# A change to a kernel

A Trainium2 kernel in raw Bass for eight cores. Each change is traced through the code before it is run; then its result is given, and at the end why.

## The inputs

The reference program's inputs, by name, type and shape, before any split over the cores:

~~~text
x: float32 [64, 64, 64, 32]
L0_conv_w1r: float32 [32, 32, 16, 16, 16]
L0_conv_w1i: float32 [32, 32, 16, 16, 16]
L0_conv_w2r: float32 [32, 32, 16, 16, 16]
L0_conv_w2i: float32 [32, 32, 16, 16, 16]
L0_conv_w3r: float32 [32, 32, 16, 16, 16]
L0_conv_w3i: float32 [32, 32, 16, 16, 16]
L0_conv_w4r: float32 [32, 32, 16, 16, 16]
L0_conv_w4i: float32 [32, 32, 16, 16, 16]
L1_conv_grid: float32 [12]
L1_conv_W: float32 [32, 8]
L2_conv_W: float32 [4, 3, 3, 32, 32]
L2_conv_b: float32 [4, 32]
L3_conv_W: float32 [32, 32, 32, 32]
~~~

## The kernel

This version passes the check below. Parts that the changes do not touch are left out, as marked.

~~~python
from contextlib import ExitStack
import concourse.bass as bass
from concourse import mybir
F32 = mybir.dt.float32
BF16 = mybir.dt.bfloat16
ALU = mybir.AluOpType
ACT = mybir.ActivationFunctionType
AX_X = mybir.AxisListType.X
D = H = W = 64
C = 32
G = 16
PAIR = 2
NP = D // PAIR
# ... lines 14 to 23 left out
KNOTS, BASES, ORDER = 12, 8, 3
# ... lines 25 to 39 left out
    def sem(self, name):
        return self.ctx.enter_context(self.nc.semaphore(f"{self.tag}_{name}"))
# ... lines 42 to 60 left out
        self.s_ms = pl.sem("s_ms")
        self.s_own = pl.sem("s_own")
        self.s_pm = pl.sem("s_pm")
        self.s_dev = pl.sem("s_dev")
        self.s_dev2 = pl.sem("s_dev2")
        self.s_sq = pl.sem("s_sq")
        self.s_pv = pl.sem("s_pv")
        self.s_vr = pl.sem("s_vr")
        self.s_ve = pl.sem("s_ve")
        self.s_rstd = pl.sem("s_rstd")
        self.s_mh = pl.sem("s_mh")
def row_stats_start(dve, st, i, x):
    for g in range(G):
        ins = dve.bn_stats(st.bn[:, g, :], x[:, g * 128:g * 128 + 128])
    ins.then_inc(st.s_bn, 1)
    dve.wait_ge(st.s_bn, i + 1)
    dve.tensor_tensor(st.ms[:, :], st.bn[:, :, 1], st.bn[:, :, 4], ALU.add).then_inc(st.s_ms, 1)
    dve.wait_ge(st.s_ms, i + 1)
    dve.tensor_tensor(st.own[:, :, :], st.ms[:].unsqueeze(2).broadcast_to([128, G, PAIR]),
                      st.var[:, :, 0].unsqueeze(1).broadcast_to([128, G, PAIR]), ALU.mult).then_inc(st.s_own, 1)
def row_stats_middle(dve, st, i):
    dve.wait_ge(st.s_pm, i + 1)
    dve.tensor_tensor(st.dev[:, :, :], st.bn[:, :, 1::3], st.pm.unsqueeze(2).broadcast_to([128, G, 2]),
                      ALU.subtract).then_inc(st.s_dev, 1)
    dve.wait_ge(st.s_dev, i + 1)
    dve.scalar_tensor_tensor(st.dev2[:, :, :], st.dev[:, :, :], float(W), st.dev[:, :, :],
                             ALU.mult, ALU.mult).then_inc(st.s_dev2, 1)
    dve.wait_ge(st.s_dev2, i + 1)
    dve.tensor_tensor(st.sq[:, :, :], st.dev2[:, :, :], st.bn[:, :, 2::3], ALU.add).then_inc(st.s_sq, 1)
def row_stats_end(dve, st, i, p):
    dve.wait_ge(st.s_pv, i + 1)
    dve.tensor_reduce(st.vr[:, :, :], st.pv.rearrange("p (d g c) -> p d g c", d=PAIR, c=2), AX_X,
                      ALU.add).then_inc(st.s_vr, 1)
    if later(i):
        dve.wait_ge(st.s_rstd, i - 1)
    dve.wait_ge(st.s_vr, i + 1)
    dve.tensor_scalar(st.ve[p][:, :, :], st.vr[:, :, :], EPS, None, ALU.add).then_inc(st.s_ve, 1)
    dve.wait_ge(st.s_ve, i + 1)
    dve.transpose(st.turned[p][:], st.ve[p][:].rearrange("q d g -> q (d g)")).then_inc(st.s_turn, 1)
def row_mean_tensor(pe, st, i):
    pe.wait_ge(st.s_ms, i + 1)
    pe.matmul(st.pm, st.avg[:, :], st.ms[:, :], start=True, stop=True).then_inc(st.s_pm, 1)
def row_variance_tensor(pe, st, i):
    pe.wait_ge(st.s_sq, i + 1)
    for d2 in range(PAIR):
        ins = pe.matmul(st.pv[:, d2 * 32:d2 * 32 + 32], st.var[:, d2, :],
                        st.sq[:, :, :].rearrange("p g c -> p (g c)"), start=True, stop=True)
    ins.then_inc(st.s_pv, 1)
def row_stats_root(pool, st, i, p):
    pool.wait_ge(st.s_turn, i + 1)
    pool.tensor_tensor(st.root[p][:], st.turned[p][:, 0:1], st.mhalf[:, 0, 0:1], ALU.pow).then_inc(st.s_rstd, 1)
class ForwardStats:
    def __init__(self, pl):
        self.bn = [pl.sb(f"bn{p}", [128, G, 6]) for p in range(2)]
        self.sums = pl.sb("sums", [128, 2, G])
        self.avg_in = pl.sem("avg_in")
        self.minus_mean = [pl.sb(f"minus_mean{p}", [128, G]) for p in range(2)]
        self.dev = pl.sb("dev", [128, G, 2])
        self.dev2 = pl.sb("dev2", [128, G, 2])
        self.sq2 = pl.sb("sq2", [128, G, 2])
        self.ve = pl.sb("ve", [128, 2, G])
        self.turned = [pl.sb(f"turned{p}", [128, PAIR * G]) for p in range(2)]
        self.root = [pl.sb(f"root{p}", [128, PAIR]) for p in range(4)]
        self.rstd = pl.sb("rstd", [128, PAIR, 2 * G])
        self.mhalf = pl.sb("mhalf", [128, PAIR])
        self.avg = pl.sb("avg", [128, 128])
        self.pmv = pl.ps("pmv")[:, 0:2 * G]
        self.s_bn, self.s_ms, self.s_pmv = pl.sem("s_bn"), pl.sem("s_ms"), pl.sem("s_pmv")
        self.s_mean, self.s_dev, self.s_dev2 = pl.sem("s_mean"), pl.sem("s_dev"), pl.sem("s_dev2")
        self.s_sq2, self.s_sq = pl.sem("s_sq2"), pl.sem("s_sq")
        self.s_ve, self.s_turn, self.s_root = pl.sem("s_ve"), pl.sem("s_turn"), pl.sem("s_root")
        self.s_rstd, self.s_mh = pl.sem("s_rstd"), pl.sem("s_mh")
class Layer0:
    QUARTER = NP // 4
    RING, EARLY = 5, 4
    FIRST = RING + 2
    PIECES = 4
    ZBUFS, MOVED = 4, 8
    def __init__(self, nc, ctx, once, weights):
        pl = Places(nc, ctx, "L0")
# ... lines 141 to 146 stand in the diff
        self.w_in = [pl.sem(f"w_in{p}") for p in range(self.FIRST)]
        self.fd, self.ed = pl.sb("fd", [128, 128]), pl.sb("ed", [128, 2, 128])
        self.diag = pl.sb("diag", [128, 8])
        self.tables_in = pl.sem("tables_in")
        self.z_out = [pl.sem(f"z_out{p}") for p in range(self.ZBUFS)]
        self.read = 0
    def read_back(self, eng, spectra_dram, lo, hi, cut=0, cuts=1):
        for p in range(self.ZBUFS):
            eng.wait_ge(self.z_out[p], 64 * ((hi + self.ZBUFS - 1 - p) // self.ZBUFS))
        quarter, width = lo // self.QUARTER, KW * 1024 // cuts
        rows = PAIR * (hi - lo)
        at, many = 0, 2 * rows
        eng.dma_start(self.modes[4 * at + quarter:4 * (at + many - 1) + quarter + 1:4, cut * width:(cut + 1) * width],
                      spectra_dram[quarter].rearrange("r d k s f -> (r d) (k s f)")
                      [at:at + many, cut * width:(cut + 1) * width]).then_inc(self.modes_in, 16)
        self.read += 1
    def row_of(self, image, ri):
        quarter, at = divmod(image, D // 4)
        return 4 * (ri * D // 4 + at) + quarter
    def all_in(self, eng):
        eng.wait_ge(self.modes_in, 16 * self.read)
# ... lines 168 to 175 stand in the diff
        turn, slot = divmod(half - self.FIRST, self.RING)
        return slot, (half - self.FIRST if turn == 0 else half - self.RING), turn + 2
    def weights_of(self, half):
        slot = self.place(half)[0]
        return self.once[slot - self.RING] if slot >= self.RING else self.w_buf[slot]
    def load_weights(self, eng, half):
        eng.dma_start(self.weights_of(half)[:, :], self.weights[half]).then_inc(self.w_in[self.place(half)[0]], 16)
    def load_piece(self, eng, half, piece):
        eng.dma_start(self.weights_of(half)[piece::self.PIECES], self.weights[half][piece::self.PIECES]
                      ).then_inc(self.w_in[self.place(half)[0]], 16)
    def loaded(self, half):
        slot, _, times = self.place(half)
        return self.w_in[slot], 16 * (self.PIECES + times - 1)
def phase_forward(nc, x, consts, spectra_dram, l0):
    with ExitStack() as ctx:
        pl = Places(nc, ctx, "A")
        BUFS = 5
        last, (once, turned) = l0.w_buf[l0.EARLY], l0.once
        X = [once[:, 0:ROW], once[:, ROW:2 * ROW], last[:, 0:ROW], last[:, ROW:2 * ROW], pl.sb("x4", [128, ROW])[:]]
        XN = [turned[:, p * ROW:(p + 1) * ROW] for p in range(2)]
        rows = [pl.sb(f"rows{p}", [128, G, 2, PAIR * KHP]) for p in range(2)]
        ZBUFS = l0.ZBUFS
        Z = [pl.sb(f"z{p}", [128, PAIR, KHP, 2, G // 2]) for p in range(ZBUFS)]
        fh = pl.sb("fh", [128, 2 * PAIR * KHP])
        fw = pl.sb("fw", [128, 2, 128])
        P_h = [pl.ps(f"ph{b}") for b in range(3)]
        P_z = [[pl.ps(f"pz{p}{half}") for half in range(2)] for p in range(2)]
        st = ForwardStats(pl)
        s_const = pl.sem("const")
        x_in = [pl.sem(f"x_in{p}") for p in range(BUFS)]
        z_out = l0.z_out
        s_xn = {"act": pl.sem("xn_act"), "pool": pl.sem("xn_pool")}
        s_h, s_rows, s_w, s_z = pl.sem("h"), pl.sem("rows"), pl.sem("w"), pl.sem("z")
        xv = x.rearrange("(n d) h w c -> n h d (w c)", d=PAIR)
        block = ctx.enter_context(nc.Block())
        STEPS = NP + 3
        BANKS = [(0, 6), (6, 11), (11, 16)]
        ON_ACT = 8
        PIECE_AT = {2 + 7 * i // 4: divmod(i, l0.PIECES) for i in range(l0.EARLY * l0.PIECES)}
        READ_AT = {hi + 4 + cut: (hi - l0.QUARTER, hi, cut) for hi in (8, 16, 24) for cut in range(4)}
        def store(eng, n, signs):
            p, (quarter, at) = n % ZBUFS, divmod(n, l0.QUARTER)
            eng.wait_ge(s_z, 2 * (n + 1))
            for sign in signs:
                for ri in range(2):
                    lo = sign * 64 + ri * 32
                    dst = spectra_dram[quarter, ri, at * PAIR:(at + 1) * PAIR, :, sign]
# ... lines 223 to 229 stand in the diff
                for d2 in range(PAIR):
                    row = l0.row_of(n * PAIR + d2, ri)
# ... lines 232 to 238 stand in the diff
                sp.dma_start(X[s % BUFS], xv[s]).then_inc(x_in[s % BUFS], 16)
            load(0)
            sp.dma_start(st.avg[:], consts["avg"]).then_inc(st.avg_in, 16)
            load(1)
            for dst, name in ((fh, "fh0"), (fw, "fw0")):
                sp.dma_start(dst[:], consts[name]).then_inc(s_const, 16)
            load(2)
            for s in range(STEPS):
                if s + 3 < NP:
                    if s + 3 >= BUFS:
                        for e in s_xn.values():
                            sp.wait_ge(e, s + 3 - BUFS + 1)
                    load(s + 3)
                if s == 4:
                    for dst, name in ((l0.fd, "fd0"), (l0.ed, "ed0"), (l0.diag, "diag8")):
                        sp.dma_start(dst[:], consts[name]).then_inc(l0.tables_in, 16)
                if NP - 2 <= s <= NP:
                    for e in s_xn.values():
                        sp.wait_ge(e, NP - 3)
                    for piece in ((0,), (1,), (2, 3))[s - NP + 2]:
                        l0.load_piece(sp, l0.EARLY, piece)
# ... lines 260 to 270 stand in the diff
                sp.wait_ge(e, NP)
            for piece in range(l0.PIECES):
                l0.load_piece(sp, l0.RING, piece)
            l0.moved_in(sp, NP - 2)
        @block.scalar
        def _(act):
            def keep_rows(n, b):
                lo, hi = BANKS[b]
                act.wait_ge(s_h, len(BANKS) * n + b + 1)
                if b == 0 and n >= 2:
                    act.wait_ge(s_w, n - 1)
                act.activation(rows[n % 2][:, lo:hi].rearrange("p g r n -> p (g r n)"),
                               P_h[b][:, 0:(hi - lo) * 2 * PAIR * KHP], ACT.Copy).then_inc(s_rows, 1)
            for s in range(NP + 1):
                if s >= 1:
                    keep_rows(s - 1, 0)
                if s < NP:
                    act.wait_ge(st.s_mean, s + 1)
                    if s >= 2:
                        act.wait_ge(s_h, len(BANKS) * (s - 1))
                    for g in range(ON_ACT):
                        ins = act.activation(XN[s % 2][:, g * 128:g * 128 + 128].rearrange("p (c w) -> p c w", c=2),
                                             X[s % BUFS].rearrange("p (w g c) -> p g c w", g=G, c=2)[:, g],
                                             ACT.Identity, bias=st.minus_mean[s % 2][:, g:g + 1])
                    ins.then_inc(s_xn["act"], 1)
# ... lines 296 to 303 stand in the diff
                pool.wait_ge(st.s_turn, n + 1)
                if n >= 4:
                    pool.wait_ge(st.s_rstd, PAIR * (n - 3))
                pool.tensor_tensor(st.root[n % 4][:], st.turned[n % 2][:, 0:PAIR], st.mhalf[:], ALU.pow).then_inc(st.s_root, 1)
            pool.memset(st.mhalf[:], -0.5).then_inc(st.s_mh, 1)
            pool.wait_ge(st.s_mh, 1)
            for n in range(NP):
                pool.wait_ge(st.s_mean, n + 1)
                if n >= 2:
                    pool.wait_ge(s_h, len(BANKS) * (n - 1))
                pool.tensor_tensor(XN[n % 2][:, ON_ACT * 128:].rearrange("p (g c w) -> p g c w", c=2, w=W),
                                   X[n % BUFS].rearrange("p (w g c) -> p g c w", g=G, c=2)[:, ON_ACT:],
                                   st.minus_mean[n % 2][:, ON_ACT:].unsqueeze(2).unsqueeze(3)
                                   .broadcast_to([128, G - ON_ACT, 2, W]), ALU.add).then_inc(s_xn["pool"], 1)
# ... lines 318 to 323 stand in the diff
                p = m % ZBUFS
                dve.wait_ge(st.s_root, m + 1)
                if m >= 1:
                    dve.wait_ge(s_z, 2 * m)
                for d2 in range(PAIR):
                    dve.transpose(st.rstd[:, d2], st.root[m % 4][:, d2:d2 + 1].broadcast_to([128, 2 * G])
                                  ).then_inc(st.s_rstd, 1)
                dve.wait_ge(st.s_rstd, PAIR * (m + 1))
                dve.wait_ge(s_w, m + 1)
                stored = len([n for n in range(min(m, NP - l0.MOVED)) if n % ZBUFS == p])
                if stored:
                    dve.wait_ge(z_out[p], 64 * stored)
                moved = len([n for n in range(NP - l0.MOVED, m) if n % ZBUFS == p])
                if moved:
                    dve.wait_ge(l0.moved[p], 16 * 8 * moved)
                for half in range(2):
                    dve.tensor_tensor(Z[p][:, :, :, half].rearrange("p d h g -> p g d h"),
                                      P_z[m % 2][half][:, 0:8 * PAIR * KHP].rearrange("p (g d h) -> p g d h", g=8, d=PAIR),
                                      st.rstd[:, :, half * 8:half * 8 + 8].rearrange("p d g -> p g d").unsqueeze(3)
                                      .broadcast_to([128, 8, PAIR, KHP]), ALU.mult).then_inc(s_z, 1)
            for s in range(STEPS):
                k, m = s - 1, s - 3
                if s < NP:
                    dve.wait_ge(x_in[s % BUFS], 16 * (s // BUFS + 1))
                    xg = X[s % BUFS].rearrange("p (w g c) -> p g w c", g=G, c=2)
                    for g in range(G):
                        ins = dve.bn_stats(st.bn[s % 2][:, g, :], xg[:, g])
                    ins.then_inc(st.s_bn, 1)
                    dve.wait_ge(st.s_bn, s + 1)
                    dve.tensor_tensor(st.sums[:, 0], st.bn[s % 2][:, :, 1], st.bn[s % 2][:, :, 4], ALU.add).then_inc(st.s_ms, 1)
                if m >= 0:
                    spectra(m)
                if s <= NP:
                    dve.wait_ge(st.s_pmv, s + 1)
                if s < NP:
                    dve.tensor_tensor(st.dev[:, :, :], st.bn[s % 2][:, :, 1::3], st.pmv[:, 0:G].unsqueeze(2).broadcast_to([128, G, 2]),
                                      ALU.subtract).then_inc(st.s_dev, 1)
                if 0 <= k < NP:
                    if k >= 1:
                        dve.wait_ge(st.s_turn, k)
                    dve.tensor_scalar(st.ve[:], st.pmv[:, G:2 * G].unsqueeze(1).broadcast_to([128, 2, G]), 1.0 / W, EPS,
                                      ALU.mult, ALU.add).then_inc(st.s_ve, 1)
                if s < NP:
                    dve.wait_ge(st.s_dev, s + 1)
                    dve.scalar_tensor_tensor(st.dev2[:, :, :], st.dev[:, :, :], float(W), st.dev[:, :, :],
                                             ALU.mult, ALU.mult).then_inc(st.s_dev2, 1)
                if 0 <= k < NP:
                    dve.wait_ge(st.s_ve, k + 1)
                    if k >= 2:
                        dve.wait_ge(st.s_root, k - 1)
                    dve.transpose(st.turned[k % 2][:], st.ve[:].rearrange("p a g -> p (a g)")).then_inc(st.s_turn, 1)
                if s < NP:
                    dve.wait_ge(st.s_dev2, s + 1)
                    dve.tensor_tensor(st.sq2[:, :, :], st.dev2[:, :, :], st.bn[s % 2][:, :, 2::3], ALU.add).then_inc(st.s_sq2, 1)
                    if s >= 2:
                        for e in s_xn.values():
                            dve.wait_ge(e, s - 1)
                    dve.tensor_scalar(st.minus_mean[s % 2][:, :], st.pmv[:, 0:G], -1.0, None, ALU.mult).then_inc(st.s_mean, 1)
                    dve.wait_ge(st.s_sq2, s + 1)
                    dve.tensor_tensor(st.sums[:, 1], st.sq2[:, :, 0], st.sq2[:, :, 1], ALU.add).then_inc(st.s_sq, 1)
        @block.tensor
        def _(pe):
            pe.wait_ge(st.avg_in, 16)
            def averages(s):
                lo, hi = (0 if s < NP else G), (2 * G if s >= 1 else G)
                if s < NP:
                    pe.wait_ge(st.s_ms, s + 1)
                if s >= 1:
                    pe.wait_ge(st.s_sq, s)
                    pe.wait_ge(st.s_mean, s)
                    pe.wait_ge(st.s_dev, s)
                if s >= 2:
                    pe.wait_ge(st.s_ve, s - 1)
                pe.matmul(st.pmv[:, lo:hi], st.avg[:, :], st.sums[:].rearrange("p a g -> p (a g)")[:, lo:hi],
                          start=True, stop=True).then_inc(st.s_pmv, 1)
            def over_h(n, b):
                if b == 0:
                    pe.wait_ge(s_xn["act"], n + 1)
                    pe.wait_ge(s_xn["pool"], n + 1)
                if n >= 1:
                    pe.wait_ge(s_rows, len(BANKS) * (n - 1) + b + 1)
                lo, hi = BANKS[b]
                width = 2 * PAIR * KHP
                for g in range(lo, hi):
                    ins = pe.matmul(P_h[b][:, (g - lo) * width:(g - lo + 1) * width], XN[n % 2][:, g * 128:g * 128 + 128],
# ... lines 409 to 419 left out
            for s in range(NP + 2):
                if s <= NP:
# ... lines 422 to 424 left out
                if 1 <= s <= NP:
# ... lines 426 to 428 left out
                if 1 <= s <= NP:
# ... lines 430 to 433 left out
        pl = Places(nc, ctx, "B")
# ... lines 435 to 593 left out
class LayerConstants:
    KG = KNOTS // 4
    def __init__(self, nc, ctx, while_made, consts, params):
        pl, tmp = Places(nc, ctx, "K", side="right"), Places(nc, while_made, "M", side="right")
# ... lines 598 to 682 left out
    def conv_bias(self, dve):
        self.own_channel(dve, self.bias)
        pairs = self.BT[:].rearrange("q (g e) -> q g e", e=2)
        self.link(dve, dve.tensor_reduce(self.both[:], pairs, AX_X, ALU.add))
        self.link(dve, dve.scalar_tensor_tensor(pairs, self.both[:].unsqueeze(2).broadcast_to([128, G, 2]), -0.5, pairs,
                                                ALU.mult, ALU.add))
        self.own_channel(dve, self.apart)
    def knot_products(self, dve):
# ... lines 691 to 693 left out
        def gap(a, b):
            lo = KNOTS * a + b
            return flat[:, lo:lo + (KNOTS + 1) * (BASES - 1) + 1:KNOTS + 1]
# ... lines 697 to 732 left out
def phase_images(nc, x, keep, conv3_w, images_dram, spectra3_dram, mixed_dram, out):
    with ExitStack() as ctx:
        pl = Places(nc, ctx, "C")
# ... lines 736 to 865 left out
        def copies(eng, i, lo, hi, at, cols, sem):
            for k, w4 in [divmod(n, 4) for n in range(lo, hi)]:
# ... lines 868 to 873 left out
        def store_z(eng, i, p, channels):
# ... lines 875 to 877 left out
            for c2 in channels:
                for ri in range(2):
                    lo = c2 * 64 + ri * 32
                    at = i % PART_PAIRS * PAIR * M3
                    eng.dma_start(spectra3_dram[i // PART_PAIRS, :, :, c2, ri, at:at + PAIR * M3],
                                  Z[p][lo:lo + 32]).then_inc(z_out[p], 16)
# ... lines 884 to 1281 left out
        def _(pe):
# ... lines 1283 to 1327 left out
            def conv(i, b):
                if b == 0:
                    pe.wait_ge(s_sg, 2 * i + 2)
                lo, bank = b * 512, block_bank("x3", i, b)
                blocks = range(max(4 * b - 1, 0), min(4 * b + 5, 16))
                for blk in blocks:
                    c0 = max((4 * blk - 1) * C, lo)
                    c1 = min((4 * blk + 5) * C, lo + 512)
                    off = (4 * blk - 1) * C
                    for dh in range(3):
                        ins = pe.matmul(bank[:, c0 - lo:c1 - lo], SG[:, blk, PAIR * dh:PAIR * dh + 128],
# ... lines 1339 to 1640 left out
~~~

## The check

Each version is built for the chip and then run in the instruction-level simulator with its race detector on. The run must end, and the outputs must be finite and agree with the reference within bounds. A version can fail by a data race, a semaphore race, a deadlock, NaN or inf, wrong values, a read of memory that it has not written, or a refusal by the build. The simulator fills memory that was never written with NaN and refuses most reads of bytes that still belong to an earlier tile.

## Change 1, to the kernel above

~~~diff
--- before.py
+++ after.py
@@ -141,6 +141,7 @@
         self.weights = weights
         self.modes = pl.sb("modes", [128, KW * 1024])
         self.modes_in, self.moved = pl.sem("modes_in"), [pl.sem(f"moved{p}") for p in range(self.ZBUFS)]
+        self.moved_pool = pl.sem("moved_pool")
         self.w_buf = [pl.sb(f"w{p}", [128, 4096]) for p in range(self.RING)]
         right = Places(nc, once, "L0", side="right")
         self.once = [right.sb(f"once{p}", [128, 4096]) for p in range(self.FIRST - self.RING)]
@@ -168,8 +169,10 @@
         self.moved_in(eng, NP)
     def moved_in(self, eng, pairs):
         for p in range(self.ZBUFS):
-            ours = [n for n in range(NP - self.MOVED, pairs) if n % self.ZBUFS == p]
-            eng.wait_ge(self.moved[p], 16 * 8 * len(ours))
+            ours = [n for n in range(NP - self.MOVED, min(pairs, NP - 3)) if n % self.ZBUFS == p]
+            more = [n for n in (NP - 2, NP - 1) if n < pairs and n % self.ZBUFS == p]
+            eng.wait_ge(self.moved[p], 16 * (8 * len(ours) + 4 * len(more)))
+        eng.wait_ge(self.moved_pool, 16 * (8 + 4 * (pairs - (NP - 2))))
     def place(self, half):
         if half < self.FIRST:
             return half, None, 1
@@ -223,7 +226,7 @@
                     eng.dma_start(dst.rearrange("d k f -> k d f"),
                                   Z[p][lo:lo + 32, :, sign:sign + M].rearrange("k d h a g -> k d (h a g)")
                                   ).then_inc(z_out[p], 16)
-        def move(eng, n, sign):
+        def move(eng, n, sign, sem):
             eng.wait_ge(s_z, 2 * (n + 1))
             for ri in range(2):
                 lo = sign * 64 + ri * 32
@@ -232,7 +235,7 @@
                     dst = l0.modes[row:row + 1, :].rearrange("o (k f) -> o k f", k=32)
                     eng.dma_start(dst[:, :, sign * 256:sign * 256 + 256],
                                   Z[n % ZBUFS][lo:lo + 32, d2, sign:sign + M].rearrange("k h a g -> k (h a g)")
-                                  ).then_inc(l0.moved[n % ZBUFS], 16)
+                                  ).then_inc(sem, 16)
         @block.sync
         def _(sp):
             def load(s):
@@ -260,11 +263,11 @@
                 if 3 <= s < NP + 3 - l0.MOVED:
                     store(sp, s - 3, (0, 1))
                 if s >= NP + 3 - l0.MOVED:
-                    for sign in (0, 1) if s - 3 < NP - 2 else (0,):
-                        move(sp, s - 3, sign)
+                    for sign in (0, 1) if s - 3 < NP - 3 else ():
+                        move(sp, s - 3, sign, l0.moved[(s - 3) % ZBUFS])
                 if s in PIECE_AT:
                     l0.load_piece(sp, *PIECE_AT[s])
-                if s in READ_AT:
+                if s in READ_AT and s < NP - 4:
                     lo, hi, cut = READ_AT[s]
                     l0.read_back(sp, spectra_dram, lo, hi, cut, 4)
             for e in s_xn.values():
@@ -296,8 +299,11 @@
                 if s >= 1:
                     keep_rows(s - 1, 1)
                     keep_rows(s - 1, 2)
+                if s in READ_AT and s >= NP - 4:
+                    lo, hi, cut = READ_AT[s]
+                    l0.read_back(act, spectra_dram, lo, hi, cut, 4)
             for n in (NP - 2, NP - 1):
-                move(act, n, 1)
+                move(act, n, 1, l0.moved[n % ZBUFS])
         @block.gpsimd
         def _(pool):
             def root(n):
@@ -318,6 +324,10 @@
                 if n >= 1:
                     root(n - 1)
             root(NP - 1)
+            for sign in range(2):
+                move(pool, NP - 3, sign, l0.moved_pool)
+            for n in (NP - 2, NP - 1):
+                move(pool, n, 0, l0.moved_pool)
         @block.vector
         def _(dve):
             def spectra(m):
~~~

### Trace

1. The hunks, in order, with NP = 32, ZBUFS = 4, MOVED = 8 and QUARTER = 8.
 - Hunk 1 adds one semaphore, `moved_pool`, to `Layer0`.
 - Hunk 2 rewrites `moved_in`: new counts for `moved[p]`, plus a wait on `moved_pool`.
 - Hunks 3 and 4 give `move` a `sem` parameter and increment it.
 - Hunk 5 (sync): moves are issued only for pairs below NP - 3, and `read_back` only for s < 28.
 - Hunk 6 (scalar): `read_back` is issued for s >= 28; the two final moves name `l0.moved[n % ZBUFS]`.
 - Hunk 7 (gpsimd): moves of pair 29 with both signs, then of pairs 30 and 31 with sign 0, all on `moved_pool`.

2. Which pairs are moved, and by whom? Sync enters the branch at `s >= NP + 3 - l0.MOVED`, that is s = 27..34, so pairs 24..31. The new condition `s - 3 < NP - 3` keeps 24, 25, 26, 27 and 28, with both signs. Gpsimd takes 29 with both signs, 30 sign 0 and 31 sign 0. Scalar takes 30 sign 1 and 31 sign 1. Each pair and sign occurs once, so no part of `modes` is skipped or written twice.

3. Totals. One `move` call issues 2 `ri` times 2 `d2` = 4 DMAs, that is 64. On `moved[0]`: pairs 24 and 28 give 256. On `moved[1]`: pair 25 gives 128. On `moved[2]`: pair 26 gives 128 and scalar's 30 gives 64, total 192. On `moved[3]`: 27 and 31 likewise give 192. On `moved_pool`: 128 + 64 + 64 = 256. `moved_in(eng, 32)` asks for 16*8*2 = 256, 128, 16*(8+4) = 192, 192, and 16*(8+8) = 256 on the pool semaphore. All five agree with the totals, so the full wait neither hangs nor passes early.

4. Vector's reuse of Z. `spectra(m)` waits `l0.moved[p]` for `16 * 8 * moved`, counting pairs from 24 up to m - 1 with the same slot. At m = 28 that is pair 24, 128 on `moved[0]`; m = 29 needs pair 25; m = 30 needs 26; m = 31 needs 27. All four pairs are still moved by sync onto `moved[p]`. Could pair 28 fill pair 24's count? Its move waits `s_z` >= 58, which `spectra(28)` raises only after its own wait for 128. Likewise 30 and 31 cannot add to `moved[2]` or `moved[3]` before 26 and 27 are complete. This closes at `dve.wait_ge(l0.moved[p], 16 * 8 * moved)`.

5. `read_back` on scalar. `READ_AT` has keys 12..15, 20..23 and 28..31. The last four are (16, 24, cut). Scalar's loop runs s = 0..32 and reaches all four; sync issues the other eight. `self.read` still reaches 12. Scalar waits each `z_out[p]` for 64 * ((24 + 3 - p) // 4) = 384, six stores per slot, covering pairs 0..23. `z_out` receives nothing after that, so 384 is the full total and the DRAM bytes have landed.

6. Can that wait make a cycle? Pair 23 is stored by sync at s = 26. Sync there needs `s_xn` >= 25 for load(29), and `s_z` >= 48 from vector's `spectra(23)` at its s = 26. Scalar at s = 28 has already done the centring of pair 28 and kept the rows of pair 27, so neither needs a later scalar instruction. No cycle.

7. Destinations. The moved `read_back` has quarter 16 // 8 = 2 and writes rows 2, 6, ..., 126. The moves concern images 48..63, for which `row_of` gives quarter 3: rows 3, 7, ..., 127. They are disjoint, so concurrent issue from scalar, sync and gpsimd does not collide.

8. Legality of gpsimd's DMAs. They go from SBUF `Z` to SBUF `modes`, with no PSUM operand. Each of the 32 partitions supplies a run of 256 elements, so descriptors are few. The Trainium skill's DMA page allows plain copies from GpSimd. The `s_z` wait is inside `move`, so the data has been written by vector. Pool's `root(31)` needs `s_turn` 32, which vector raises at s = 32 without any gpsimd move. No hang here.

9. The partial wait at the end of sync: `l0.moved_in(sp, NP - 2)`. With pairs = 30, `ours` is 24..28 and `more` is empty. The values are `moved[0]` 256, `moved[1]` 128, `moved[2]` 128 and `moved[3]` 128. Those close as in step 4: increments beyond them come only after those counts were reached. The new wait is `eng.wait_ge(self.moved_pool, 16 * (8 + 4 * (pairs - (NP - 2))))` = 128, meant to say that pair 29's eight DMAs have landed.

10. Can other increments meet 128? Gpsimd issues eight DMAs for pair 29, then `move(pool, 30, 0, l0.moved_pool)`. Between them stands only `eng.wait_ge(s_z, 62)`, raised by `spectra(30)` on vector at s = 33. `spectra(30)` waits `moved[2]`, meaning pair 26, and for nothing on `moved_pool`. No instruction waits for pair 29 before pair 30's four DMAs start, and pair 31's may follow in the same way.

11. Does the queue order completions? The Trainium skill's page "DMA: Bandwidth & Descriptors" states that two DMAs in flight sharing one semaphore let a later one's early engine completions fill the count of an earlier one, and that only a full count proves that data landed. For example, 120 increments from pair 29 and 8 from pair 30 make 128 while part of pair 29 is still being read from `Z[1]`. Sharing the gpsimd queue does not close this.

12. Is the overlap reachable? When `root(31)` has its input, `spectra(29)` has already run, because vector executes it at s = 32 before the transpose for k = 31. Gpsimd therefore issues pair 29's DMAs late, and `spectra(30)` comes next on vector. Pair 30's are likely issued while 29's are in flight, and sync may be at its final wait.

13. Did the old wait have this weakness? Pair 29 was on `moved[1]`, whose total through pair 29 was 256, and no later pair used slot 1. Pair 30 shared `moved[2]` with 26, but `spectra(30)` held it back. The per-slot separation gave the ordering, and the single pool semaphore removes it for 29 against 30 and 31.

14. A consequence may follow: `Z[1]` belongs to phase_forward's context and its bytes can be reused by the next phase. Which later access relies on sync's wait is in left-out lines, so a data race there is not asserted. The ambiguous wait stands without it.

15. Weighing. Coverage, final counts, Z reuse, the moved `read_back` and deadlock all close. What stays open is the wait for 128 on `moved_pool`, which increments of pair 30 or 31 can meet in place of pair 29's. The forecast is that the race detector reports this as a semaphore race; the doubt is whether it treats DMAs on one gpsimd queue as ordered.

Verdict before the run: it fails with a semaphore race (chance of passing: 17 in 100).

### Result

The version failed with a semaphore race.

~~~text
SemaphoreRace: SP (I-3631) waits for semaphore $105 L0_moved_pool >= 128, which can be met by Pool (I-1154) (incremented it to 16), Pool (I-1155) (incremented it to 32), Pool (I-1156) (incremented it to 48), Pool (I-1157) (incremented it to 64), Pool (I-1159) (incremented it to 80), Pool (I-1160) (incremented it to 96), Pool (I-1161) (incremented it to 112), Pool (I-1162) (incremented it to 128) and also by Pool (I-1164) (incremented it to 144), Pool (I-1165) (incremented it to 160), Pool (I-1166) (incremented it to 176), Pool (I-1167) (incremented it to 192), Pool (I-1169) (incremented it to 208), Pool (I-1170) (incremented it to 224), Pool (I-1171) (incremented it to 240), Pool (I-1172) (incremented it to 256): on hardware the wait may pass after either.
~~~

## Trying a fix

Step 10 of the trace found it: SP's wait for 128 on `L0_moved_pool` means pair 29's I-1154 to I-1162, but I-1164 to I-1172, pairs 30 and 31, are ordered after neither the wait nor those increments. A separate semaphore for these pairs separates the counts without delaying Pool.

~~~diff
--- before.py
+++ after.py
@@ -142,5 +142,5 @@
         self.modes = pl.sb("modes", [128, KW * 1024])
         self.modes_in, self.moved = pl.sem("modes_in"), [pl.sem(f"moved{p}") for p in range(self.ZBUFS)]
-        self.moved_pool = pl.sem("moved_pool")
+        self.moved_pool, self.moved_late = pl.sem("moved_pool"), pl.sem("moved_late")
         self.w_buf = [pl.sb(f"w{p}", [128, 4096]) for p in range(self.RING)]
         right = Places(nc, once, "L0", side="right")
@@ -173,5 +173,7 @@
             more = [n for n in (NP - 2, NP - 1) if n < pairs and n % self.ZBUFS == p]
             eng.wait_ge(self.moved[p], 16 * (8 * len(ours) + 4 * len(more)))
-        eng.wait_ge(self.moved_pool, 16 * (8 + 4 * (pairs - (NP - 2))))
+        eng.wait_ge(self.moved_pool, 16 * 8)
+        if pairs > NP - 2:
+            eng.wait_ge(self.moved_late, 16 * 4 * (pairs - (NP - 2)))
     def place(self, half):
         if half < self.FIRST:
@@ -328,5 +330,5 @@
                 move(pool, NP - 3, sign, l0.moved_pool)
             for n in (NP - 2, NP - 1):
-                move(pool, n, 0, l0.moved_pool)
+                move(pool, n, 0, l0.moved_late)
         @block.vector
         def _(dve):
~~~

`moved_pool` now totals 128, all from pair 29, so every wait for 128 is a full count. `moved_late` totals 128 from pairs 30 and 31; only the call with `NP` waits for it, and for all of it. SP's wait before the next phase still covers pair 29. The risks are one more semaphore against the limit, and a second fault in left-out lines around the moved DMAs. Both look small beside the closed count. Chance of passing: 84 in 100.

The patched version passed the check.

The pass confirms that separate semaphores remove the race. The patched version was not run on a chip. The patch cures the fault: no wait is added between Pool's moves, and change 1's division of work stays. It costs one semaphore. The forecast's "only the call with `NP` waits for it" holds for the printed calls; left-out lines may hold others. No other printed wait shows the same slip.

## Why change 1 failed

The deciding rule is on the Trainium skill's DMA page: two DMAs in flight on one semaphore can fill each other's count, and one issuing queue does not order completions. Before the change, pair 29 was the last user of `moved[1]`, so its wait asked for the full total, and `spectra(30)` held pair 30 back until pair 26 had landed. By that page the shared wait could pass early on a chip, but what next touches the bytes of `Z[1]` is in left-out lines, so actual corruption is unclear.

The trace in hindsight. The forecast was right, by the true cause; steps 10 and 11 decided it. The result settles the doubt in step 15: the increments of these DMAs on one gpsimd queue are not taken as ordered for this wait. Step 12's timing is an estimate, and the finding does not need it. Step 14 rested on left-out lines and rightly asserted nothing; neither the failure nor the pass of the patched version settles it.

To carry over. When DMAs move to a semaphore shared by several groups, check every wait for a partial count: unless something orders the later group's issue after the earlier group's full count or after the wait itself, the later increments can meet it, even from the same queue.
